# A change to a kernel

A Trainium2 kernel in raw Bass for eight cores. Each change is traced through the code before it is run; then its result is given, and at the end why.

## The inputs

From the reference program:

~~~python
kernel_name = 'mk_prb_d1_jaxref_1024_a22f3e'
def setup_inputs(seed: int = 0):
    np.random.seed(seed)
    _w = jnp.asarray
    def _L0_attn_setup():
        import jax, jax.numpy as jnp
        import numpy as np
        B, N, H = (4, 4096, 1024)
        NUM_HEADS = 16
        HEAD_DIM = H // NUM_HEADS
        EPS = 1e-05
        def _layernorm(x, g, b):
            mu = jnp.mean(x, axis=-1, keepdims=True)
            var = jnp.mean(jnp.square(x - mu), axis=-1, keepdims=True)
            return (x - mu) * jax.lax.rsqrt(var + EPS) * g + b
        key = jax.random.key(seed)
        ks = jax.random.split(key, 12)
        s = 0.02
        return {'x': jax.random.normal(ks[0], (B, N, H), dtype=jnp.float32), 'w_qkv': jax.random.normal(ks[1], (3 * H, H), dtype=jnp.float32) * s, 'b_qkv': jax.random.normal(ks[2], (3 * H,), dtype=jnp.float32) * s, 'w_g1': jax.random.normal(ks[3], (HEAD_DIM, H), dtype=jnp.float32) * s, 'b_g1': jax.random.normal(ks[4], (HEAD_DIM,), dtype=jnp.float32) * s, 'w_g2': jax.random.normal(ks[5], (H, HEAD_DIM), dtype=jnp.float32) * s, 'b_g2': jax.random.normal(ks[6], (H,), dtype=jnp.float32) * s, 'w_out': jax.random.normal(ks[7], (H, H), dtype=jnp.float32) * s, 'b_out': jax.random.normal(ks[8], (H,), dtype=jnp.float32) * s, 'ln_g': jnp.ones((H,), dtype=jnp.float32), 'ln_b': jnp.zeros((H,), dtype=jnp.float32)}
    _L0_attn_in = _L0_attn_setup()
    def _L0_ffn_setup():
        import jax, jax.numpy as jnp
        import numpy as np
        B, T, D, E, TOP_K = (4, 4096, 1024, 8, 2)
        CAPACITY_FACTOR = 1.5
        key = jax.random.key(seed)
        k1, k2, k3 = jax.random.split(key, 3)
        x = jax.random.normal(k1, (B, T, D), dtype=jnp.float32)
        Wr = jax.random.normal(k2, (E, D), dtype=jnp.float32) * 0.02
        We = jax.random.normal(k3, (E, D, D), dtype=jnp.float32) * 0.02
        return {'x': x, 'Wr': Wr, 'We': We}
    _L0_ffn_in = _L0_ffn_setup()
    _d = {
        "L0_attn_x": _L0_attn_in["x"],
        "L0_attn_w_qkv": _L0_attn_in["w_qkv"],
        "L0_attn_b_qkv": _L0_attn_in["b_qkv"],
        "L0_attn_w_g1": _L0_attn_in["w_g1"],
        "L0_attn_b_g1": _L0_attn_in["b_g1"],
        "L0_attn_w_g2": _L0_attn_in["w_g2"],
        "L0_attn_b_g2": _L0_attn_in["b_g2"],
        "L0_attn_w_out": _L0_attn_in["w_out"],
        "L0_attn_b_out": _L0_attn_in["b_out"],
        "L0_attn_ln_g": _L0_attn_in["ln_g"],
        "L0_attn_ln_b": _L0_attn_in["ln_b"],
        "L0_ffn_Wr": _L0_ffn_in["Wr"],
        "L0_ffn_We": _L0_ffn_in["We"],
    }
    _x0 = _d["L0_attn_x"]
    _d["L0_attn_x"] = jax.random.normal(jax.random.fold_in(jax.random.key(seed), 1), (8, 2048, 1024), dtype=_x0.dtype)
    del _x0
    return _d
~~~

## The kernel

This version passes the check below. Parts that the changes do not touch are left out, as marked.

~~~python
import contextlib
import numpy as np
import concourse.bass as bass
import concourse.mybir as mybir
from concourse.bass_utils import run_bass_kernel_spmd
F32 = mybir.dt.float32
BF16 = mybir.dt.bfloat16
U32 = mybir.dt.uint32
I32 = mybir.dt.int32
AF = mybir.ActivationFunctionType
ALU = mybir.AluOpType
AX = mybir.AxisListType
T = 2048
D = 1024
HC = 8
NT = 16
NB = 4
E = 8
CAP = 769
ET = 7
SURE = 4
SE = ET * 128
NSLOT = E * SE
NJE = E * ET
NV = 5
EPS = 1e-5
class Count:
# ... lines 28 to 30 left out
    def up(self, k):
        self.n += k
        return (self, self.n)
class Lane:
    def __init__(self, sem):
        self.count = Count(sem)
        self.steps = []
        self.made = []
        self.passed = {}
    def after(self, *toks):
        for tok in toks:
            if tok is None:
                continue
            c, v = tok
            if self.passed.get(c, 0) < v:
                self.passed[c] = v
                self.steps.append((None, c, v))
    def add(self, c, k):
        self.made.append((c, k))
        return c.up(k)
    def run(self, make, *toks, sig=True):
        self.after(*toks)
        if not sig:
            self.steps.append((make, None, 0))
            return None
        self.steps.append((make, self.count, 1))
        return self.add(self.count, 1)
    def move(self, slot, out, in_, *toks):
        self.after(*toks)
        self.steps.append((lambda eng: eng.dma_start(out=out, in_=in_), slot, 16))
        return self.add(slot, 16)
    def now(self):
        return (self.count, self.count.n)
# ... lines 64 to 68 left out
        self.steps, self.made = [], []
# ... lines 70 to 75 left out
        self.steps, self.made, self.passed = outer, made + self.made, known
    def play(self, eng, steps=None, vals=None):
        for make, c, v in (self.steps if steps is None else steps):
            if make is None:
                eng.wait_ge(c.sem, v)
            elif isinstance(make, tuple) and make[0] == "read":
                vals = [eng.value_load(make[1][0:1, k:k + 1]) for k in range(E)]
            elif isinstance(make, tuple):
                _, key, floor, body, skip = make
                with eng.If(vals[key] > floor):
                    self.play(eng, body, vals)
                if skip:
                    with eng.Else():
                        for d, base, k in skip:
                            if base > 0:
                                eng.wait_ge(d.sem, base)
# ... lines 92 to 96 left out
def build_nc():
    nc = bass.Bass("TRN2", target_bir_lowering=False)
    def din(n, s):
        return nc.dram_tensor(n, s, F32, kind="ExternalInput").ap()
    x_tm = din("x_tm", [T, D])
    wq_t = din("wq_t", [D, D])
    wk_t = din("wk_t", [D, D])
    wv_t = din("wv_t", [D, D])
# ... lines 105 to 107 left out
    wr_t = din("wr_t", [128, HC * E])
    we = din("we", [E, D, D])
# ... lines 110 to 115 left out
    gam_d = din("gam", [128, HC])
    bet_d = din("bet", [128, HC])
    ltri_d = din("ltri", [128, 128])
# ... lines 119 to 125 stand in the diff
        def counter(n):
            return Count(ctx.enter_context(nc.semaphore(n)))
        xnt = sb("xnt", [128, NT * D], BF16)
        vq = sb("vq", [128, NT * D], BF16)
        stage = sb("stage", [128, NT * D], BF16)
        wring = [sb(f"wr{i}", [128, HC * D], BF16) for i in range(3)]
        wlate = sb("wlate", [128, 2 * HC * D], BF16)
        wsl = [w[:] for w in wring] + [wlate[:, 0:HC * D], wlate[:, HC * D:2 * HC * D],
                                       stage[:, 0:HC * D]]
        wv3 = [w.rearrange("p (c o) -> p c o", c=HC) for w in wsl]
        xnT = xnt[:].rearrange("p (c t) -> p c t", c=HC)
        zT = xnT
        v_sb = vq[:].rearrange("p (n d) -> p n d", n=NT)
        qT = vq[:].rearrange("p (c t) -> p c t", c=HC)
        def cut(region, at, n, d=BF16):
            k = 2 if d == F32 else 1
            a = region[:, at // 2: at // 2 + n * k]
            return a.bitcast(d) if d != BF16 else a
        KB = 1024
        xf = [cut(wlate, (16 + i * 4) * KB, D, F32) for i in range(4)]
        xhi = [cut(stage, i * 2 * KB, D) for i in range(4)]
        lo = [cut(stage, (8 + i * 2) * KB, D) for i in range(2)]
# ... lines 148 to 153 stand in the diff
                                                                 c=NJE)
        nil = cut(stage, 30 * KB, D)
        qT = [cut(vq, i * 8 * KB, HC * 512).rearrange("p (c k) -> p c k", c=HC) for i in range(2)]
        n_sb = [cut(vq, (16 + i * 2) * KB, D) for i in range(8)]
        th = [cut(stage, (26 + i * 2) * KB, 512, F32) for i in range(2)]
        t1 = [cut(stage, (30 + i) * KB, 512) for i in range(2)]
# ... lines 160 to 174 stand in the diff
        wg1_sb = sb("wg1_sb", [128, HC, 64], BF16)
        wg2_sb = sb("wg2_sb", [64, D], BF16)
        wr_f = sb("wr_f", [128, HC, E], F32)
        wr_hl = sb("wr_hl", [128, HC, 2 * E], BF16)
        ident = sb("ident_sb", [128, 128], BF16)
# ... lines 180 to 187 left out
        eps_sb = sb("eps_sb", [128, 1], F32)
        half_sb = sb("half_sb", [128, 1], F32)
        warm = sb("warm", [128, 1], F32)
        bst = sb("bst", [128, 2, 2, 6], F32)
        mv = sb("mv", [128, 2, 2], F32)
# ... lines 193 to 200 stand in the diff
        nb = sb("nb", [128, 32], F32)
        zs = sb("zs", [128, 32], F32)
        mn = sb("mn", [128, HC], F32)
# ... lines 204 to 208 left out
        lr2 = sb("lr2", [128, NT, 2 * E], F32)
        lg = sb("lg", [128, NT, E], F32)
        mx = sb("mx", [128, NT, 8], F32)
        mi = sb("mi", [128, NT, 8], U32)
        ef = sb("ef", [128, 2, NT], F32)
        io_i = sb("io_i", [128, E], I32)
        io_f = sb("io_f", [128, E], F32)
        oh = sb("oh", [128, 2, NT * E], F32)
        hb = sb("hb", [128, NT * E], BF16)
# ... lines 218 to 232 stand in the diff
        prow = sb("prow", [128, 2 * NT], F32)
        pcol = sb("pcol", [128, 2 * NT], F32)
        ecol = sb("ecol", [128, 2 * NT], F32)
        i_row = sb("i_row", [128, 128], F32)
        i_col = sb("i_col", [128, NJE], F32)
        i_ii = sb("i_ii", [128, 128], I32)
        i_tt = sb("i_tt", [128, 2 * NT], I32)
        vals = sb("vals", [128, NV, 2 * NT], F32)
        w_bf = sb("w_bf", [128, 2 * NT], BF16)
# ... lines 242 to 248 stand in the diff
        with nc.psum_tensor("PS", [128, 4096], F32) as PS:
            bank = [PS[:, 512 * b: 512 * (b + 1)] for b in range(8)]
            bankh = [b.bitcast(BF16) for b in bank]
            btok = [None] * 8
            PE = Lane(ctx.enter_context(nc.semaphore("s_pe")))
            DV = Lane(ctx.enter_context(nc.semaphore("s_dv")))
            AC = Lane(ctx.enter_context(nc.semaphore("s_ac")))
            GP = Lane(ctx.enter_context(nc.semaphore("s_gp")))
            SP = Lane(ctx.enter_context(nc.semaphore("s_sp")))
            def mm(out, l, r, start, stop, *toks, sig=False):
                return PE.run(lambda e: e.matmul(out, l, r, start=start, stop=stop),
                              *toks, sig=sig)
            def tr(out, in_, *toks, sig=False):
                return PE.run(lambda e: e.transpose(out, in_, ident[:]), *toks, sig=sig)
            def act(out, in_, func, *toks, bias=0.0, scale=1.0, acc=None):
                if acc is None:
                    return AC.run(lambda e: e.activation(out, in_, func, bias=bias, scale=scale),
                                  *toks)
                return AC.run(lambda e: e.activation(out, in_, func, bias=bias, scale=scale,
                                                     accum_out=acc), *toks)
            def tcopy(lane, out, in_, *toks):
                if lane is AC:
                    return AC.run(lambda e: e.copy(out, in_), *toks)
                return lane.run(lambda e: e.tensor_copy(out, in_), *toks)
            def tt(lane, out, a, b, op, *toks):
                return lane.run(lambda e: e.tensor_tensor(out, a, b, op), *toks)
            def ts(lane, out, a, s1, op0, s2, op1, *toks):
                if op1 is None:
                    return lane.run(lambda e: e.tensor_scalar(out, a, s1, None, op0=op0), *toks)
                return lane.run(lambda e: e.tensor_scalar(out, a, s1, s2, op0=op0, op1=op1),
                                *toks)
            def stt(lane, out, a, s, b, op0, op1, *toks):
                return lane.run(lambda e: e.scalar_tensor_tensor(out, a, s, b, op0=op0, op1=op1),
                                *toks)
            def mset(lane, out, v, *toks):
                return lane.run(lambda e: e.memset(out, v), *toks)
            c_small = counter("c_small")
# ... lines 286 to 296 stand in the diff
            mset(DV, ones[:], 1.0)
# ... lines 298 to 316 stand in the diff
                    late["ltri"] = GP.move(c_smal2, ltri[:], ltri_d, stat[t])
                    for dst, src in ((bk_sb[:], bk_d), (bq_sb[:], bq_d), (bg1_sb[:], bg1_d),
                                     (bg2_sb[:], bg2_d), (gam_sb[:], gam_d), (bet_sb[:], bet_d),
# ... lines 320 to 332 stand in the diff
            t_nil = mset(GP, nil, 0.0)
            c_wg = counter("c_wg")
            def head_small():
                a = tcopy(DV, wr_hl[:, :, 0:E], wr_f[:], t_wrf)
                b = tt(DV, wr_hl[:, :, E:2 * E], wr_f[:], wr_hl[:, :, 0:E], ALU.subtract, a)
                tcopy(DV, io_f[:], io_i[:], t_iota)
# ... lines 339 to 347 stand in the diff
            lo_tok = {}
            evh = {}
            evl = {}
            trl = {}
            trh = {}
# ... lines 353 to 357 left out
            def h_stats(t):
                s = t % 2
                DV.run(lambda e: e.bn_stats(bst[:, s, 0, :], xf[t % 4][:, 0:512]),
                       x_tok[t], stat.get(t - 2))
                m = DV.run(lambda e: e.bn_stats(bst[:, s, 1, :], xf[t % 4][:, 512:1024]))
                ag[t] = DV.run(lambda e: e.bn_aggr(mv[:, s, :], bst[:, s, :, :].rearrange(
                    "p a b -> p (a b)")), m)
            def h_root(t):
                s = t % 2
                sq[t] = act(sd[:, s:s + 1], mv[:, s, 1:2], AF.Sqrt, ag[t], t_const,
                            bias=eps_sb[:, 0:1])
# ... lines 369 to 379 left out
            def h_hi(t):
# ... lines 381 to 384 left out
                xd_tok[t] = SP.move(c_xd[t % 4], xn_d[128 * t:128 * (t + 1), :], xhi[t % 4],
                                    hi_tok[t])
            def h_trans(t, src, b, dst, tok, after):
                for c in range(HC):
                    p = tr(bankh[b][:, 128 * c:128 * (c + 1)], src[:, 128 * c:128 * (c + 1)],
                           tok, btok[b], t_idn, sig=(c == HC - 1))
                btok[b] = tcopy(DV, dst, bankh[b].rearrange("p (c k) -> p c k", c=HC), p, after)
                return p, btok[b]
            def h_v(t, h):
                b = 3 + 2 * (t % 2) + h
# ... lines 395 to 401 stand in the diff
            def h_router(t):
                lgt = bank[7][:, 16 * t:16 * (t + 1)]
                for c in range(HC):
                    mm(lgt, xnT[:, c, 128 * t:128 * (t + 1)], wr_hl[:, c, :], c == 0, False,
                       t_wrlo)
                for c in range(HC):
# ... lines 408 to 428 stand in the diff
                    h_vout(s - 1, 0, *v0)
                if s + 2 < NT:
                    h_root(s + 2)
                if v1:
                    h_vout(s - 4, 1, *v1)
                if 1 <= s <= NT:
                    trl[s - 1], evl[s - 1] = h_trans(s - 1, lo[(s - 1) % 2], 2, xloT[(s - 1) % 2],
                                                     lo_tok[s - 1], rt.get(s - 3))
# ... lines 437 to 472 left out
            def r_count():
# ... lines 474 to 479 left out
                e = act(ex[:], dd[:], AF.Exp, tk["dd"])
                tk["cp"] = tcopy(DV, cpos[:], bank[7][:, 0:128], p)
                btok[7] = tk["cnt"] = tcopy(DV, cnt_i[:], bank[7][:, 128:128 + E], p)
                a = ts(DV, wt[:, 0, :], ex[:], 1.0, ALU.add, None, None, e)
                a = DV.run(lambda e: e.reciprocal(wt[:, 0, :], wt[:, 0, :]), a)
                tk["wt"] = tt(DV, wt[:, 1, :], ex[:], wt[:, 0, :], ALU.mult, a)
            piece(r_count)
            P3 = "p k n -> p (k n)"
            def r_slots():
                for k in range(2):
# ... lines 490 to 503 stand in the diff
                DV.run(lambda e: e.tensor_single_scalar(pcol_i[:], pos_i[:], 7,
                                                        ALU.arith_shift_right), a)
                a = DV.run(lambda e: e.tensor_single_scalar(prow_i[:], pos_i[:], 127,
                                                            ALU.bitwise_and))
                tcopy(DV, prow[:], prow_i[:], a)
                b = tcopy(DV, pcol[:], pcol_i[:])
                b = stt(DV, ecol[:], ef[:].rearrange(P3), float(ET), pcol[:], ALU.mult, ALU.add, b)
                tk["place"] = stt(DV, ecol[:], over[:].rearrange(P3), 1000.0, ecol[:], ALU.mult,
                                  ALU.add, b)
# ... lines 513 to 539 left out
            def r_hot():
                for v in range(NV):
                    tk["hot"] = GP.run(lambda e, v=v: e.tensor_tensor(
                        hot_v[:, :, v, :], hot_c, wide(vals[:, v, :], NJE), ALU.mult),
                        tk["hc"], tk["vals"])
            piece(r_hot)
            def r_table():
                for i in range(2 * NT):
                    p = mm(bank[7][:, 0:NV * NJE], hot_r[:, i, :],
                           hot_v[:, i, :, :].rearrange("p v c -> p (v c)"), i == 0,
# ... lines 550 to 558 stand in the diff
            w_slot = wslot_f[:, 0, :]
            wslot = {e: (3, 4, 0, 1, 5, 2)[e % 6] for e in range(E)}
            load_we(0, 3)
# ... lines 562 to 574 stand in the diff
            ex_tok = {}
            et_tok = {}
            kv_tr = {}
            kv_pe = {}
            kf_tok = {}
            def k_proj(j):
                ch, b = j // NB, j % NB
                bk = j % 3
                for c in range(HC):
                    p = mm(bank[bk], wv3[1][:, c, 128 * ch:128 * (ch + 1)],
# ... lines 585 to 614 left out
            def k_final(ch, bk, p):
                q = slice(NB * ch, NB * ch + NB)
                tok = {}
                def least():
                    a = DV.run(lambda e: e.tensor_reduce(mn[:, ch:ch + 1], nm[:, q], AX.X,
                                                         ALU.min), kf_tok.get(ch - 1))
                    tok["s"] = act(sbs[:, q], nm[:, q], AF.Exp, a, bias=mn[:, ch:ch + 1],
                                   scale=-1.0)
# ... lines 623 to 629 left out
                def add(b):
# ... lines 631 to 644 left out
            for j in range(NJ + 2):
# ... lines 646 to 651 left out
                if j < NJ:
# ... lines 653 to 655 left out
                if route and j >= 1:
                    route.pop(0)()
            for f in k_sum:
# ... lines 659 to 664 stand in the diff
            ts(DV, gam_h[:], gam_sb[:], 0.5, ALU.mult, None, None, t_small)
            t_half = ts(DV, bet_h[:], bet_sb[:], 0.5, ALU.mult, None, None, t_small)
            q_tok = {}
# ... lines 668 to 671 left out
            ntr = {}
            th_tok = {}
            zmul = {}
            qfree = {}
# ... lines 676 to 719 left out
            def a_gate(b, c):
# ... lines 721 to 724 left out
                th_tok[u] = btok[6] = act(th[g2], bank[6], AF.Tanh, p, zmul.get(u - 2),
                                          tk["hot_free"], t_bg2h, bias=bg2h_sb[:, c:c + 1],
                                          scale=0.5)
            def a_z(b, c):
                u = 8 * b + c
                g2 = u % 2
                for i in range(4):
                    p = tr(bankh[7][:, 128 * i:128 * (i + 1)],
                           n_sb[(4 * b + i) % 8][:, 128 * c:128 * (c + 1)],
                           n_tok[4 * b + i], btok[7], sig=(i == 3))
                ntr[b] = p
                btok[7] = ts(DV, t1[g2], bankh[7][:, 0:512], gam_h[:, c:c + 1], ALU.mult,
                             bet_h[:, c:c + 1], ALU.add, p, zmul.get(u - 2), t_half,
                             tk["hot_free"], t_ez)
                zmul[u] = stt(DV, zT[:, c, 512 * b:512 * (b + 1)], th[g2], 1.0, t1[g2], ALU.add,
                              ALU.mult, btok[7], th_tok[u], qfree[b])
# ... lines 741 to 748 stand in the diff
            mo_pe = {}
            st_tok = {}
            rare_tok = {}
            XE = SURE + 1
            NJT = E * XE
            BESIDE = 7
            @contextlib.contextmanager
            def where(e, floor, *lanes):
                with contextlib.ExitStack() as st:
                    for lane in lanes:
                        st.enter_context(lane.when(e, floor))
                    yield
            def fetch_rows(done, out, col, *toks):
                GP.after(*toks)
                GP.steps.append((lambda e: e.indirect_dma_start(
                    out=out, out_offset=None, in_=xn_d,
                    in_offset=bass.IndirectOffsetOnAxis(ap=tabs[:, col:col + 1], axis=0)),
                    done, 16))
                return done.up(16)
            def m_load(J):
# ... lines 769 to 787 stand in the diff
                        p = mm(bank[bk], src[:, c, :],
# ... lines 789 to 811 stand in the diff
                    pending.append((slot, q, src, toks))
                return (c_w[slot], c_w[slot].n + 64)
            def next_quarter():
                if pending:
                    slot, q, src, toks = pending.pop(0)
                    GP.move(c_w[slot], wv3[slot][:, 2 * q:2 * q + 2, :],
                            src.rearrange("(c p) o -> p c o", p=128)[:, 2 * q:2 * q + 2, :], *toks)
            c_xb = [counter(f"c_xb{i}") for i in range(4)]
            xo_tok = {}
            xb_tok = {}
# ... lines 822 to 828 stand in the diff
                e, i = J // XE, J % XE
                if J + 1 < NJT:
                    m_trans(J + 1)
# ... lines 832 to 843 stand in the diff
                        t_we[e + 6] = quarters(wslot[e], we[e + 6:e + 7, :, :].rearrange(
                            "e a b -> (e a) b"), freed[e])
# ... lines 846 to 853 stand in the diff
                        o_base(4 * k + i, freed[3 + k])
                    if J // XE == 5 + k and i < 4:
# ... lines 856 to 866 stand in the diff
                if b == 0 and u == 1:
                    m_trans(0)
                if u % 2 and b * 8 + u >= 3:
                    m_step((b * 8 + u - 3) // 2)
            for b in range(NB + 2):
                for u in range(8):
                    if b < NB:
# ... lines 874 to 879 left out
                    if 1 <= b <= NB:
                        if u % 2 == 0:
                            a_out(4 * (b - 1) + u // 2)
                        else:
                            a_norm(4 * (b - 1) + u // 2)
# ... lines 885 to 915 stand in the diff
                    for c in range(HC):
                        mm(bank[bk], zT[:, c, 128 * t:128 * (t + 1)],
                           wv3[wo_slot][:, c, 512 * h:512 * (h + 1)], c == 0, False,
# ... lines 919 to 928 stand in the diff
                return AC.move(c_y, y[128 * t:128 * (t + 1), :], xb[t], a)
            r0_tok = {}
# ... lines 931 to 942 left out
            with nc.Block() as block:
                @block.tensor
                def _(eng):
                    PE.play(eng)
                @block.vector
                def _(eng):
                    DV.play(eng)
                @block.scalar
                def _(eng):
                    AC.play(eng)
                @block.sync
                def _(eng):
                    SP.play(eng)
                @block.gpsimd
                def _(eng):
# ... lines 958 to 960 left out
def kernel(L0_attn_x, L0_attn_w_qkv, L0_attn_b_qkv, L0_attn_w_g1, L0_attn_b_g1,
# ... lines 962 to 966 left out
    def tr(a):
# ... lines 968 to 1007 left out
~~~

## The check

Each version is built for the chip and then run in the instruction-level simulator with its race detector on. The run must end, and the outputs must be finite and agree with the reference within bounds. A version can fail by a data race, a semaphore race, a deadlock, NaN or inf, wrong values, a read of memory that it has not written, or a refusal by the build. The simulator fills memory that was never written with NaN and refuses most reads of bytes that still belong to an earlier tile. The race detector takes semaphore waits and drains, with what follows from them, as order. Queue order serves between TensorE's matmuls and transposes, except in the row-tile case below; on another engine it does not order a compute instruction's write after an earlier compute instruction's read, whatever the distance. It also counts as data races, when nothing orders them, two engines on one PSUM bank and 32-partition quadrant, reads included; two matmuls from different row tiles of one tiling mode into one bank and quadrant; and two Pool instructions in which different Q7 cores both read or both write the same 16 partitions, the cores being counted from each operand's start partition. A wait on an engine's compute instruction covers its earlier compute instructions. Most reads of SBUF or PSUM bytes last written under another tensor's name are refused, padding included.

## Change 1, to the kernel above

~~~diff
--- before.py
+++ after.py
@@ -119,7 +119,7 @@
     ident_d = din("ident", [128, 128])
     y = nc.dram_tensor("y", [T, D], F32, kind="ExternalOutput").ap()
     xn_d = nc.dram_tensor("xn_d", [T, D], BF16, kind="Internal").ap()
-    eo_d = nc.dram_tensor("eo_d", [NSLOT + 128, D], BF16, kind="Internal").ap()
+    eo_d = nc.dram_tensor("eo_d", [2 * T + NSLOT, D], BF16, kind="Internal").ap()
     with contextlib.ExitStack() as ctx:
         def sb(n, s, d):
             return ctx.enter_context(nc.sbuf_tensor(n, s, d))
@@ -148,6 +148,8 @@
         xloT = [cut(stage, (12 + i * 2) * KB, D).rearrange("p (c k) -> p c k", c=HC)
                 for i in range(2)]
         xnf = [cut(stage, (16 + i * 4) * KB, D, F32) for i in range(2)]
+        wvf = [cut(wring[2 - h], 0, HC * 512, F32).rearrange("p (c o) -> p c o", c=HC)
+               for h in range(2)]
         hot_r = cut(stage, 0, 2 * NT * 128).rearrange("p (i r) -> p i r", r=128)
         hot_c = cut(stage, 8 * KB, 2 * NT * NJE).rearrange("p (i c) -> p i c", c=NJE)
         hot_v = cut(stage, 12 * KB, 2 * NT * NV * NJE).rearrange("p (i v c) -> p i v c", v=NV,
@@ -160,15 +162,13 @@
         xg = [cut(vq, i * 2 * KB, D) for i in range(8)]
         xgT = [cut(stage, (16 + i * 2) * KB, D).rearrange("p (c k) -> p c k", c=HC)
                for i in range(3)]
-        eo = [cut(stage, 22 * KB, D), cut(stage, 24 * KB, D), cut(vq, 16 * KB, D)]
-        xr = cut(vq, 18 * KB, D)
-        xrT = cut(vq, 20 * KB, D).rearrange("p (c k) -> p c k", c=HC)
-        eor = cut(vq, 22 * KB, D)
+        eo = ([cut(stage, (22 + i * 2) * KB, D) for i in range(2)]
+              + [cut(vq, (16 + i * 2) * KB, D) for i in range(4)])
         xb = ([cut(wring[1], i * 4 * KB, D, F32) for i in range(4)]
               + [cut(stage, i * 4 * KB, D, F32) for i in range(4)]
               + [cut(wring[2], i * 4 * KB, D, F32) for i in range(4)]
               + [cut(wlate, i * 4 * KB, D, F32) for i in range(4)])
-        ga_sb, gb_sb = xg[0:4], xg[4:8]
+        rows_sb = [cut(vq, i * 4 * KB, 2 * D) for i in range(4)]
         bv_sb = sb("bv_sb", [128, D], F32)
         bo_sb = bv_sb
         gh = sb("gh", [64, T], BF16)
@@ -193,8 +193,11 @@
         sd = sb("sd", [128, 2], F32)
         rs = sb("rs", [128, 2], F32)
         nmr = sb("nmr", [128, 2], F32)
-        eT = [sb(f"eT{i}", [128, 512], BF16) for i in range(3)]
-        e_sb = [sb(f"e_sb{i}", [128, 512], BF16) for i in range(2)]
+        ek = sb("ek", [128, 3 * D], BF16)
+        eT = [ek[:, 512 * i:512 * (i + 1)] for i in range(3)]
+        e_sb = [ek[:, 512 * (3 + i):512 * (4 + i)] for i in range(2)]
+        xr, eor = ek[:, 0:D], ek[:, 2 * D:3 * D]
+        xrT = ek[:, D:2 * D].rearrange("p (c k) -> p c k", c=HC)
         kv_sb = sb("kv_sb", [128, HC, 128], BF16)
         kacc = sb("kacc", [128, 128], F32)
         nm = sb("nm", [128, 32], F32)
@@ -218,15 +221,11 @@
         dd = sb("dd", [128, NT], F32)
         ex = sb("ex", [128, NT], F32)
         wt = sb("wt", [128, 2, NT], F32)
-        ctmp = sb("ctmp", [128, 2, NT * E], F32)
+        ctmp = lr2[:].rearrange("p n e -> p (n e)").rearrange("p (k m) -> p k m", k=2)
         cpos = sb("cpos", [128, NT * E], F32)
         pos = sb("pos", [128, 2, NT], F32)
         over = sb("over", [128, 2, NT], F32)
-        slot_f = sb("slot_f", [128, 2, NT], F32)
-        away = sb("away", [128, 2, NT], F32)
-        slot = sb("slot", [128, 2 * NT], U32)
         pz_i = sb("pz_i", [128, 2], I32)
-        pz_f = sb("pz_f", [128, 2], F32)
         pos_i = sb("pos_i", [128, 2 * NT], I32)
         prow_i = sb("prow_i", [128, 2 * NT], I32)
         pcol_i = sb("pcol_i", [128, 2 * NT], I32)
@@ -242,7 +241,12 @@
         w_left = sb("w_left", [128, 2 * NT], F32)
         cnt_i = sb("cnt_i", [128, E], I32)
         tok_f = sb("tok_f", [128, NJE], F32)
-        tabs = sb("tabs", [128, NJE], U32)
+        idle = sb("idle", [128, NJE], F32)
+        tok_i = i_ii[:, 0:NJE]
+        tabs = sb("tabs", [128, NJE], I32)
+        dtab = sb("dtab", [128, NJE], U32)
+        spare_i = sb("spare_i", [128, NJE], I32)
+        spare = sb("spare", [128, NJE], F32)
         wslot_f = sb("wslot_f", [128, 2, NJE], F32)
         gam_h = sb("gam_h", [128, HC], F32)
         bet_h = sb("bet_h", [128, HC], F32)
@@ -286,11 +290,11 @@
             c_smal2 = counter("c_smal2")
             c_x = [counter(f"c_x{i}") for i in range(4)]
             c_w = [counter(f"c_w{i}") for i in range(6)]
-            c_wb = counter("c_wb")
             c_xd = [counter(f"c_xd{i}") for i in range(4)]
             def load_x(t, *toks):
                 return SP.move(c_x[t % 4], xf[t % 4], x_tm[128 * t:128 * (t + 1), :], *toks)
-            x_tok = {0: load_x(0), 1: load_x(1)}
+            x_tok = {0: load_x(0)}
+            x_tok[1] = load_x(1, x_tok[0])
             t_wrf = AC.move(counter("c_wrf"), wr_f[:].rearrange("p c e -> p (c e)"), wr_t)
             mset(DV, eps_sb[:], EPS)
             mset(DV, half_sb[:], -0.5)
@@ -298,19 +302,30 @@
             t_const = mset(DV, kv_sb[:], 0.0)
             t_idn = GP.move(counter("c_idn"), ident[:], ident_d)
             tk = {}
-            act(warm[:], eps_sb[:], AF.Sqrt, t_const)
-            def w_half(slot, src, h, *toks):
-                return GP.move(c_w[slot] if h == 0 else c_wb, wv3[slot][:, :, 512 * h:512 * (h + 1)],
-                               src.rearrange("(c p) o -> p c o", p=128)[:, :, 512 * h:512 * (h + 1)],
-                               *toks)
             def w_load(slot, src, *toks):
                 return GP.move(c_w[slot], wv3[slot], src.rearrange("(c p) o -> p c o", p=128), *toks)
             t_we = {}
             def load_we(e, slot, *toks):
                 t_we[e] = w_load(slot, we[e:e + 1, :, :].rearrange("e a b -> (e a) b"), *toks)
-            t_wv = [w_half(0, wv_t, 0), w_half(0, wv_t, 1)]
-            x_tok[2] = load_x(2, t_wv[0])
-            x_tok[3] = load_x(3, x_tok[2])
+            wv_in = {}
+            t_wv = {}
+            def wv_load(lane, h, q, *toks):
+                wv_in[h, q] = lane.move(
+                    counter(f"c_wv{h}{q}"), wvf[h][:, 2 * q:2 * q + 2, :],
+                    wv_t.rearrange("(c p) o -> p c o", p=128)[:, 2 * q:2 * q + 2,
+                                                              512 * h:512 * (h + 1)], *toks)
+            def wv_cast(lane, h, c):
+                t_wv[h, c] = tcopy(lane, wv3[0][:, c, 512 * h:512 * (h + 1)], wvf[h][:, c, :],
+                                   wv_in[h, c // 2])
+            for q in range(4):
+                wv_load(AC, 0, q)
+            act(warm[:], eps_sb[:], AF.Sqrt, t_const)
+            x_tok[2] = load_x(2, wv_in[0, 3])
+            wv_load(SP, 1, 0)
+            wv_load(SP, 1, 1)
+            x_tok[3] = load_x(3)
+            wv_load(SP, 1, 2)
+            wv_load(SP, 1, 3)
             late = {}
             def head_loads(t):
                 if t == 3:
@@ -320,13 +335,15 @@
                                      (bv_sb[:], bv_d)):
                         late["small"] = SP.move(c_small, dst, src, stat[t])
                 if t == 6:
-                    late["wk"] = w_load(1, wk_t, stat[t])
+                    late["wk"] = w_load(1, wk_t, stat[t], *[t_wv[1, c] for c in range(HC)])
                 if t == NT - 1:
-                    late["wq"] = w_load(2, wq_t, stat[t])
+                    late["wq"] = w_load(2, wq_t, stat[t], *[t_wv[0, c] for c in range(HC)])
                     GP.move(c_wg, wg1_sb[:].rearrange("p c o -> p (c o)"), wg1_t)
                     late["wg"] = GP.move(c_wg, wg2_sb[:], wg2_t)
             GP.run(lambda e: e.iota(io_i[:], [[1, E]], base=0, channel_multiplier=0))
-            GP.run(lambda e: e.iota(pz_i[:], [[0, 2]], base=NSLOT, channel_multiplier=1))
+            GP.run(lambda e: e.iota(pz_i[:], [[0, 2]], base=0, channel_multiplier=2))
+            GP.run(lambda e: e.iota(spare_i[:], [[128, NJE]], base=2 * T + 1,
+                                    channel_multiplier=1))
             GP.run(lambda e: e.iota(i_ii[:], [[1, 128]], base=0, channel_multiplier=0))
             t_iota = GP.run(lambda e: e.iota(i_tt[:].rearrange("p (k n) -> p k n", k=2),
                                              [[0, 2], [1, NT]], base=0, channel_multiplier=0))
@@ -339,9 +356,12 @@
                 tcopy(DV, i_row[:], i_ii[:])
                 tcopy(DV, i_col[:], i_ii[:, 0:NJE])
                 tcopy(DV, vals[:, 1, :], i_tt[:])
-                DV.run(lambda e: e.tensor_scalar(vals[:, 0, :], pz_i[:, 0:1].broadcast_to(
-                    [128, 2 * NT]), float(NSLOT), None, op0=ALU.subtract))
-                return b, tcopy(DV, pz_f[:], pz_i[:])
+                tcopy(DV, spare[:], spare_i[:])
+                for k in range(2):
+                    a = DV.run(lambda e, k=k: e.tensor_scalar(
+                        vals[:, 0, NT * k:NT * (k + 1)], pz_i[:, 0:1].broadcast_to([128, NT]),
+                        float(k + 1), None, op0=ALU.add))
+                return b, a
             stat = {}
             xnf_tok = {}
             hi_tok = {}
@@ -395,7 +415,7 @@
                 for c in range(HC):
                     p = mm(bank[b], xnT[:, c, 128 * t:128 * (t + 1)],
                            wv3[0][:, c, 512 * h:512 * (h + 1)], c == 0, c == HC - 1,
-                           t_wv[h], evh[t], btok[b], sig=(c == HC - 1))
+                           t_wv[h, c], evh[t], btok[b], sig=(c == HC - 1))
                 return b, p
             def h_vout(t, h, b, p):
                 v_tok[t] = btok[b] = tcopy(AC, v_sb[:, t, 512 * h:512 * (h + 1)], bank[b], p)
@@ -408,21 +428,35 @@
                     rt[t] = mm(lgt[:, 0:E], xloT[t % 2][:, c, :], wr_hl[:, c, 0:E], False,
                                c == HC - 1, evl[t], sig=(c == HC - 1))
             h_stats(0)
+            wv_cast(DV, 0, 0)
+            wv_cast(AC, 0, 1)
             h_root(0)
             h_norm(0)
-            h_stats(1)
-            h_root(1)
-            t_wrlo, t_iof = head_small()
+            wv_cast(AC, 0, 3)
             for s in range(NT + 4):
                 if s < NT:
                     h_hi(s)
+                if s == 0:
+                    wv_cast(DV, 0, 2)
+                    h_stats(1)
+                    h_root(1)
+                    wv_cast(DV, 0, 4)
+                    wv_cast(AC, 0, 5)
+                    trh[0], evh[0] = h_trans(0, xhi[0], 0, xnT[:, :, 0:128], hi_tok[0], None)
+                    wv_cast(DV, 0, 6)
+                    wv_cast(AC, 0, 7)
+                if s == 1:
+                    t_wrlo, t_iof = head_small()
+                if s in (2, 3):
+                    for c in range(4 * s - 8, 4 * s - 4):
+                        wv_cast(AC, 1, c)
                 if s + 2 < NT:
                     h_stats(s + 2)
                 if s + 1 < NT:
                     h_norm(s + 1)
                 v0 = h_v(s - 1, 0) if 1 <= s <= NT else None
                 v1 = h_v(s - 4, 1) if s >= 4 else None
-                if s < NT:
+                if 1 <= s < NT:
                     trh[s], evh[s] = h_trans(s, xhi[s % 4], s % 2,
                                              xnT[:, :, 128 * s:128 * (s + 1)], hi_tok[s], None)
                 if v0:
@@ -490,14 +524,9 @@
                     tk["ct"] = tt(DV, ctmp[:, k, :], oh[:, k, :], cpos[:], ALU.mult, tk["cp"])
                 a = DV.run(lambda e: e.reduce_sum(
                     pos[:].rearrange(P3),
-                    ctmp[:].rearrange("p k (n e) -> p (k n) e", e=E), axis=AX.X), tk["ct"])
+                    ctmp.rearrange("p k (n e) -> p (k n) e", e=E), axis=AX.X), tk["ct"])
                 tk["pos"] = a
                 b = tk["ov"] = ts(DV, over[:], pos[:], float(CAP), ALU.is_ge, None, None, a)
-                c = stt(DV, slot_f[:], ef[:], float(SE), pos[:], ALU.mult, ALU.add)
-                d = ts(DV, away[:], slot_f[:], -1.0, ALU.mult, pz_f[:, 0:1], ALU.add, c, t_iof)
-                d = tt(DV, away[:], away[:], over[:], ALU.mult, d, b)
-                d = tt(DV, slot_f[:], slot_f[:], away[:], ALU.add, d)
-                tk["si"] = tcopy(DV, slot[:], slot_f[:].rearrange(P3), d)
             piece(r_slots)
             def r_place():
                 a = tcopy(DV, pos_i[:], pos[:].rearrange(P3), tk["pos"])
@@ -550,9 +579,14 @@
                            i == 2 * NT - 1, tk["hot"], btok[7], sig=(i == 2 * NT - 1))
                 tk["hot_free"] = p
                 got = [bank[7][:, v * NJE:(v + 1) * NJE] for v in range(NV)]
-                a = tcopy(DV, tok_f[:], got[0], p)
-                a = stt(DV, tok_f[:], got[1], 128.0, tok_f[:], ALU.mult, ALU.add, a)
-                tk["tab"] = tcopy(DV, tabs[:], tok_f[:], a)
+                a = ts(DV, tok_f[:], got[0], -1.0, ALU.add, None, None, p)
+                a = stt(DV, tok_f[:], got[1], 256.0, tok_f[:], ALU.mult, ALU.add, a)
+                b = ts(DV, idle[:], tok_f[:], 0.0, ALU.is_lt, None, None, a)
+                a = tt(DV, tok_i, tok_f[:], idle[:], ALU.add, b)
+                tk["tab"] = DV.run(lambda e: e.tensor_single_scalar(
+                    tabs[:], tok_i, 1, ALU.arith_shift_right), a)
+                b = tt(DV, idle[:], idle[:], spare[:], ALU.mult, a)
+                tk["dst"] = tt(DV, dtab[:], tok_f[:], idle[:], ALU.add, b)
                 a = tcopy(DV, wslot_f[:, 0, :], got[2])
                 a = tt(DV, wslot_f[:, 1, :], got[3], wslot_f[:, 0, :], ALU.add, a)
                 btok[7] = tk["tw"] = tt(DV, wslot_f[:, 0, :], got[4], wslot_f[:, 1, :], ALU.add, a)
@@ -562,13 +596,13 @@
             load_we(1, 4)
             load_we(2, 0, v_tok[NT - 1])
             c_ez = counter("c_ez")
-            for e in range(E):
-                t_ez = SP.move(
-                    c_ez, eo_d[e * SE + 128 * SURE:(e + 1) * SE, :].rearrange(
-                        "(k p) d -> p k d", p=128),
-                    nil.rearrange("p (o d) -> p o d", o=1).broadcast_to([128, ET - SURE, D]),
-                    t_nil, stat[NT - 1])
-            t_ez = SP.move(c_ez, eo_d[NSLOT:NSLOT + 128, :], nil)
+            def clear_rows():
+                for q in range(4):
+                    tk["clear"] = SP.move(
+                        c_ez, eo_d[q * T // 2:(q + 1) * T // 2, :].rearrange(
+                            "(k p) d -> p k d", p=128),
+                        nil.rearrange("p (o d) -> p o d", o=1).broadcast_to([128, 8, D]),
+                        t_nil, kv_pe[20 + q])
             t_v = v_tok[NT - 1]
             NJ = HC * NB
             nb_tok = {}
@@ -659,6 +693,8 @@
                 f()
             t_kv = kf_tok[HC - 1]
             load_we(3, 1, kv_pe[NJ - 1])
+            clear_rows()
+            t_ez = tk["clear"]
             t_bo = SP.move(counter("c_bo"), bo_sb[:], bo_d, t_kv)
             r_table()
             load_we(4, 5, tk["hot_free"])
@@ -741,8 +777,8 @@
             bg2h_sb = bg2_sb
             t_bg2h = ts(DV, bg2h_sb[:], bg2_sb[:], 0.5, ALU.mult, None, None, t_small)
             c_xg = [counter(f"c_xg{i}") for i in range(8)]
-            c_eo = [counter(f"c_eo{i}") for i in range(3)]
-            c_er = counter("c_er")
+            c_eo = [counter(f"c_eo{i}") for i in range(6)]
+            r_mark = warm
             xg_tok = {}
             xtr = {}
             xgt_tok = {}
@@ -769,19 +805,25 @@
                 xg_tok[J] = fetch_rows(c_xg[J % 8], xg[J % 8], (J // XE) * ET + J % XE, tk["tab"],
                                        xtr.get(J - 8), ao_pe[NT - 5 if J % 8 < 4 else NT - 1],
                                        *[xd_tok[t] for t in range(NT - 4, NT)])
-            def m_turn(bk, src, dst, got, *free):
+            def m_turn(bk, lane, src, dst, got, *free):
                 for c in range(HC):
                     p = tr(bankh[bk][:, 128 * c:128 * (c + 1)], src[:, 128 * c:128 * (c + 1)],
                            got, btok[bk], sig=(c == HC - 1))
-                a = btok[bk] = tcopy(AC, dst, bankh[bk].rearrange("p (c k) -> p c k", c=HC), p,
+                a = btok[bk] = tcopy(lane, dst, bankh[bk].rearrange("p (c k) -> p c k", c=HC), p,
                                      *free)
                 return p, a
             def m_trans(J):
-                xtr[J], xgt_tok[J] = m_turn(J % 2, xg[J % 8], xgT[J % 3], xg_tok[J],
+                xtr[J], xgt_tok[J] = m_turn(J % 2, AC, xg[J % 8], xgT[J % 3], xg_tok[J],
                                             mo_pe.get(J - 3))
-            def m_rows(e, i, pair, src, ready, out, done, free):
-                col = e * ET + i
-                w = w_slot[:, col:col + 1]
+            def put_rows(done, src, col, *toks):
+                GP.after(*toks)
+                GP.steps.append((lambda e: e.indirect_dma_start(
+                    out=eo_d, out_offset=bass.IndirectOffsetOnAxis(ap=dtab[:, col:col + 1], axis=0),
+                    in_=src, in_offset=None), done, 16))
+                return done.up(16)
+            def m_rows(e, i, pair, src, ready, out, free):
+                w = w_slot[:, e * ET + i:e * ET + i + 1]
+                got = []
                 for h in range(2):
                     bk = 2 + 2 * pair + h
                     for c in range(HC):
@@ -789,23 +831,31 @@
                                wv3[wslot[e]][:, c, 512 * h:512 * (h + 1)], c == 0, c == HC - 1,
                                t_we[e], ready, btok[bk], sig=(c == HC - 1))
                     half = out[:, 512 * h:512 * (h + 1)]
-                    if h == 0:
-                        a = btok[bk] = ts(DV, half, bank[bk], w, ALU.mult, None, None, p, tk["tw"],
-                                          free)
+                    if h == 0 or i >= SURE:
+                        a = ts(DV, half, bank[bk], w, ALU.mult, None, None, p, tk["tw"], *free)
                     else:
-                        b = btok[bk] = act(half, bank[bk], AF.Copy, p, tk["tw"], free, scale=w)
-                return p, SP.move(done, eo_d[e * SE + 128 * i:e * SE + 128 * (i + 1), :], out, a, b)
+                        a = act(half, bank[bk], AF.Copy, p, tk["tw"], *free, scale=w)
+                    btok[bk] = a
+                    got.append(a)
+                return p, got
+            out_tok = {}
             def m_out(J):
                 pair = 1 if J < 3 else J % 2 if J < BESIDE else J % 3
-                mo_pe[J], st_tok[J] = m_rows(J // XE, J % XE, pair, xgT[J % 3], xgt_tok[J],
-                                             eo[J % 3], c_eo[J % 3],
-                                             st_tok.get(J - 3, ntr[NB - 2] if J == 2 else None))
+                mo_pe[J], out_tok[J] = m_rows(J // XE, J % XE, pair, xgT[J % 3], xgt_tok[J],
+                                              eo[J % 6], [st_tok.get(J - 6), ntr[NB - 2] if
+                                                          2 <= J < 6 else None, t_ez])
+            def m_put(J):
+                st_tok[J] = put_rows(c_eo[J % 6], eo[J % 6], (J // XE) * ET + J % XE, tk["dst"],
+                                     t_ez, *out_tok[J])
             def m_rare(e, i, pair):
-                got = fetch_rows(counter(f"c_r{e}_{i}"), xr, e * ET + i, rare_tok.get("tr"), ntr[NB - 2])
-                tr_pe, ready = m_turn(0, xr, xrT, got, rare_tok.get("pe"), ntr[NB - 2])
-                rare_tok["tr"] = tr_pe
-                rare_tok["pe"], rare_tok["st"] = m_rows(e, i, pair, xrT, ready, eor, c_er,
-                                                        rare_tok.get("st", ntr[NB - 2]))
+                got = fetch_rows(counter(f"c_r{e}_{i}"), xr, e * ET + i, rare_tok.get("tr"),
+                                 kv_pe[NJ - 1])
+                rare_tok["tr"], ready = m_turn(0, DV, xr, xrT, got, rare_tok.get("pe"),
+                                               kv_pe[NJ - 1])
+                rare_tok["pe"], out = m_rows(e, i, pair, xrT, ready, eor,
+                                             [rare_tok.get("st"), kv_pe[NJ - 1]])
+                put = put_rows(counter(f"c_s{e}_{i}"), eor, e * ET + i, tk["dst"], t_ez, *out)
+                rare_tok["st"] = mset(GP, r_mark[:], 0.0, put)
             pending = []
             def quarters(slot, src, *toks):
                 for q in range(4):
@@ -822,7 +872,7 @@
             def o_base(t, *toks):
                 xb_tok[t] = SP.move(c_xb[t // 4], xb[t], x_tm[128 * t:128 * (t + 1), :], *toks)
             def o_bias(t):
-                xo_tok[t] = tt(GP, xb[t], xb[t], bo_sb[:], ALU.add, xb_tok[t // 4 * 4 + 3], t_bo)
+                xo_tok[t] = tt(DV, xb[t], xb[t], bo_sb[:], ALU.add, xb_tok[t // 4 * 4 + 3], t_bo)
             freed = {}
             wo = {}
             def m_step(J):
@@ -832,12 +882,12 @@
                 if i < SURE:
                     m_out(J)
                 else:
-                    with where(e, 128 * SURE, PE, DV, AC, SP):
+                    with where(e, 128 * SURE, PE, DV):
                         m_out(J)
                         pair = (J + 1) % 2 if J < BESIDE else (J + 1) % 3
-                        with where(e, 128 * (SURE + 1), PE, DV, AC, SP, GP):
+                        with where(e, 128 * (SURE + 1), PE, DV, GP):
                             m_rare(e, SURE + 1, pair)
-                            with where(e, 128 * (SURE + 2), PE, DV, AC, SP, GP):
+                            with where(e, 128 * (SURE + 2), PE, DV, GP):
                                 m_rare(e, SURE + 2, pair)
                     freed[e] = PE.now()
                     if e + 6 < E:
@@ -846,8 +896,9 @@
                     elif e + 6 == E:
                         wo["slot"] = wslot[e]
                         wo["tok"] = quarters(wslot[e], wo_t, freed[e])
-                if J + 7 < NJT and J >= 1:
-                    m_load(J + 7)
+                m_put(J)
+                if J + 8 < NJT:
+                    m_load(J + 8)
                 next_quarter()
                 for k in range(4):
                     if J // XE == 4 + k and i < 4:
@@ -856,11 +907,9 @@
                         o_bias(4 * k + i)
             def m_beside(b, u):
                 if b == 0 and u == 0:
-                    for lane in (PE, DV, AC, SP, GP):
+                    for lane in (PE, DV, GP):
                         lane.after(tk["cnt"])
                         lane.read(cnt_i)
-                    for J in range(4):
-                        m_load(J)
                 if b == 0 and u == 7:
                     for J in range(4, 8):
                         m_load(J)
@@ -885,31 +934,25 @@
                     if b >= NB:
                         m_beside(b - NB, u)
                 if b == NB - 1:
-                    load_we(5, 2, qfree[NB - 1])
+                    for J in range(4):
+                        m_load(J)
+                    t_we[5] = quarters(2, we[5:6, :, :].rearrange("e a b -> (e a) b"),
+                                       qfree[NB - 1])
+                    next_quarter()
+                    next_quarter()
             t_z = zmul[8 * NB - 1]
             for J in range(BESIDE, NJT):
                 m_step(J)
             wo_slot, t_wo = wo["slot"], wo["tok"]
-            t_st = [st_tok[NJT - 1], st_tok[NJT - 2], st_tok[NJT - 3], rare_tok["st"]]
-            t_rows = PE.now()
-            c_ga = [counter(f"c_ga{i}") for i in range(4)]
-            c_gb = [counter(f"c_gb{i}") for i in range(4)]
+            t_st = [st_tok[NJT - 1 - i] for i in range(6)] + [rare_tok["st"]]
+            c_rows = [counter(f"c_rows{i}") for i in range(4)]
             c_y = counter("c_y")
-            ga = {}
-            gb = {}
+            r_tok = {}
             rows_pe = {}
-            def gather(done, dst, col, *toks):
-                GP.after(*toks)
-                GP.steps.append((lambda e: e.indirect_dma_start(
-                    out=dst, out_offset=None, in_=eo_d,
-                    in_offset=bass.IndirectOffsetOnAxis(ap=slot[:, col:col + 1], axis=0)),
-                    done, 16))
-                return done.up(16)
             def o_rows(t):
-                i = t % 4
-                ga[t] = gather(c_ga[i], ga_sb[i], t, t_rows, tk["si"], t_ez, rows_pe.get(t - 4),
-                               r0_tok.get(t - 4), *t_st)
-                gb[t] = gather(c_gb[i], gb_sb[i], NT + t)
+                r_tok[t] = SP.move(c_rows[t % 4], rows_sb[t % 4], eo_d[256 * t:256 * (t + 1), :]
+                                   .rearrange("(p k) d -> p (k d)", k=2),
+                                   rows_pe.get(t - 4), r0_tok.get(t - 4), *t_st)
             def o_proj(t):
                 for h in range(2):
                     bk = 2 * (t % 4) + h
@@ -919,10 +962,11 @@
                            t_wo, t_z, btok[bk])
             def o_add(t):
                 s = t % 4
-                r0_tok[t] = tt(DV, xb[t], ga_sb[s], xb[t], ALU.add, ga[t], xo_tok[t])
+                r0_tok[t] = tt(DV, xb[t], rows_sb[s][:, 0:D], xb[t], ALU.add, r_tok[t], xo_tok[t])
                 for h in range(2):
-                    p = mm(bank[2 * s + h], ident[:], gb_sb[s][:, 512 * h:512 * (h + 1)], False,
-                           True, gb[t], sig=(h == 1))
+                    p = mm(bank[2 * s + h], ident[:],
+                           rows_sb[s][:, D + 512 * h:D + 512 * (h + 1)], False, True, r_tok[t],
+                           sig=(h == 1))
                 rows_pe[t] = p
                 a = tt(DV, xb[t], PS[:, 1024 * s:1024 * (s + 1)], xb[t], ALU.add, p, r0_tok[t])
                 btok[2 * s] = btok[2 * s + 1] = a
~~~

### Trace

1. Hunks in order.
- `eo_d` grows to `2*T + NSLOT` = 11264 rows.
- `wvf[h]` is an fp32 view of `wring[2-h]`.
- `eo` has 6 slots, `rows_sb` lies on `xg`, and `xr`/`xrT`/`eor` move into `ek` over `eT`/`e_sb`.
- `ctmp` aliases `lr2`. The slot tables go; `idle`, `dtab`, `spare` arrive, and `tok_i` lies on `i_ii`.
- Wv is loaded as fp32 by the AC and SP queues and cast by DV and AC. x loads, `head_small` and the first head steps move.
- `r_table` computes a source and a destination row. `clear_rows` zeroes rows 0..4095.
- `m_turn` takes a lane (AC for `m_trans`, DV for `m_rare`). `m_rows` uses DV for both halves when `i >= SURE`. `put_rows` scatters from GP. `where` drops AC and SP.
- `m_load` runs 8 ahead, expert 5 is loaded in quarters, and `o_bias` moves to DV. The final gathers become plain SP loads.

2. Do the row numbers hold? `vals[:, 0]` is 2p+1 or 2p+2, at most 256, which bf16 holds exactly. `tok_f` = 2p + k + 256n = 2·(128n+p) + k. The shift by 1 gives the token, and the read `"(p k) d -> p (k d)"` at 256t picks rows 256t+2p+k. An empty place gives -1, so `tok_i` = 0 and the destination is -1 + 4097 + p + 128·col, at most 11263. That is in range, and each row is distinct.

3. Head: is Wv complete before use? Even c of h=0 is cast on DV and odd c on AC, all by s=0, and `h_v(0, 0)` is at s=1. h=1 is cast at s=2,3, and `h_v(0, 1)` is at s=4. Each matmul waits `t_wv[h, c]`. Slot 1 is overwritten by wk only after all `t_wv[1, c]`, slot 2 by wq after all `t_wv[0, c]`. Source and destination of the HWDGE loads are both fp32, so there is no cast. `h_stats(1)` and `h_root(1)` precede `h_norm(1)`, and `head_small` comes before the first router.

4. `ctmp` over `lr2`: the writer waits `tk["cp"]`, whose PE count follows the one-hot data made from the logits. `tok_i` over `i_ii`: its readers in `head_small` are much earlier DV work, with waits in between. `idle` is rewritten after `a`, its reader. These three close.

5. Clear against scatter: four moves on `c_ez` total 64, `t_ez` is the last, and `put_rows` waits it. `t1` over `nil` waits it too. Four ranges of 1024 rows are 8·128 each.

6. Skipped tiles: `m_put(4)` runs even where `m_out(4)` does not. `eo[4]` then holds older `n_sb` bytes of the same tensor `vq`, written and finite, and they go to spare rows. On `c_eo`, a skipped tile loses its wait for `st_tok[J-6]`, but the next wait on that slot asks for the full sum of both puts. The final waits cover all six counters.

7. `rows_sb` over `xg` without the old `t_rows`: is the last transpose, J=39, ordered if `m_out(39)` is skipped? `m_trans(39)` is issued on PE before the matmuls of 38. `out_tok[38]` waits those, put 38 waits that, and SP waits `st_tok[38]`. Closed there.

8. Bank tokens across a skipped block. A 5th tile runs only if the expert's count exceeds 512. `btok` is updated while tracing the body, whether it runs or not. With AC gone from `where`, those tokens are now DV counts. If skipped, the Else side raises the DV count after `wait_ge(d.sem, base)` on DV's own counter. The details are in left-out lines, but `skip` lists what that lane made. So a skipped DV token no longer proves that an earlier AC reader of the bank has ended.

9. Output banks first: bank 5 at J=9. The rare pair is (10)%3 = 1 and the previous AC reader is J=7. The next user, J=10, waits `xgt_tok[10]`, an AC copy issued after act(7) and act(8), so the AC wait covers it.

10. Now bank 0, which `m_rare` turns through with `m_turn(0, DV, ...)`. For odd J=9: at step 9, `m_trans(10)` uses bank 0 and AC copy(10) reads it; then the skipped rare body sets `btok[0]` to DV. The next use is `m_trans(12)` at step 11, after `m_out(10)` on PE waited `xgt_tok[10]`. That is ordered.

11. Even J=14 (e=2, i=4):
- Step 13: `m_trans(14)`, bank 0; AC copy(14) reads bank 0, and `btok[0]` = AC copy(14).
- Step 14: `m_trans(15)`, bank 1, waits `btok[1]` = AC copy(13), which comes before copy(14) on AC. Then the block is traced: `m_out(14)` waits `xgt_tok[14]` only inside, and the rare turns set `btok[0]` to DV.
- Step 15: `m_trans(16)` writes bank 0, waiting `xg_tok[16]` and `btok[0]`, the DV count.

With expert 2's count at most 512, PE skips its only wait for copy(14).

12. Could another wait cover copy(14)? `xg_tok[16]` was issued at step 8 after `xtr[8]`. `m_out(13)` waits `xgt_tok[13]` and output-bank tokens of older tiles. DV in step 13 waits PE's matmuls, `tk["tw"]`, `st_tok[7]` and `t_ez`; in step 14 it only counts up. `o_bias` is not active before J=25. `mo_pe.get(13)` holds AC, not PE. Nothing printed orders AC's read of bank 0 before PE's new transposes. In the old form the rare copy was on AC and AC took the Else, so its token covered copy(14).

13. Is the skip taken? J=4, 14, 24, 34 belong to experts 0, 2, 4, 6. 4096 choices over 8 experts average 512, so at least one of these four at or below 512 is very likely. J=4 sits beside attention work whose waits may hide it; 14 and 24 have no such cover. The Trainium skill's page on PSUM says that two engines on one bank and quadrant collide, reads included.

14. Other places: the rare body needs a count above 640, unlikely here; its GP `mset` on `r_mark` waits the put, so the count carries it. Whether `e_sb` is used after the K phase stands in left-out lines. `t_we[5]` asks for 16+64, and its last two quarters are popped at J=0 and 1, well before J=25.

15. Weighing: tables, aliases and the final loads hold. The fault met first is the lost AC order on bank 0 after a skipped fifth tile of an even expert, so the forecast is a race between the AC copy and the PE transposes. The remaining doubt is the actual counts and the left-out `when` lines.

Verdict before the run: it fails with a data race (chance of passing: 14 in 100).

### Result

The version failed with a data race.

~~~text
PsumBankConflict: PSUM bank conflict (core 0): PE WRITE(PS) and the earlier Activation READ(PS) both use PSUM bank 0, partitions 0-31, and nothing orders them: the earlier instruction is Activation instruction #279 and engine PE is only synchronized with Activation instructions through #277.
Prior Instruction I-6256 : ACT TensorCopy out=[dt.bfloat16@stage_set+8192:[[16384, 128], [1, 1024]]] in=[dt.bfloat16@PS_set:[[8192, 128], [1, 1024]]]  update:S[s_ac]++1
Current Instruction I-3231 :  PE Matmult out=[dt.bfloat16@PS_set:[[8192, 128], [1, 128]]] in=[dt.bfloat16@ident_sb_set:[[128, 128], [1, 128]], dt.bfloat16@vq_set+2048:[[16384, 128], [1, 128]]] start_tensor_calc=True stop_tensor_calc=True is_transpose=True tile_size=(128, 128) tile_position=(0, 0) 
~~~

## Trying a fix

Steps 11 to 13 found it. `stage_set+8192` is `xgT[0]` and `vq_set+2048` is `xg[2]`, so copy(24), Activation #279, meets the transposes of `m_trans(26)`. #277 is copy(23), which `m_out(23)` waited. PE needs copy(J - 2) outside the skipped block.

~~~diff
--- before.py
+++ after.py
@@ -814,4 +814,5 @@
                 return p, a
             def m_trans(J):
+                PE.after(xgt_tok.get(J - 2))
                 xtr[J], xgt_tok[J] = m_turn(J % 2, AC, xg[J % 8], xgT[J % 3], xg_tok[J],
                                             mo_pe.get(J - 3))
~~~

Every `m_trans` copy runs on AC outside the blocks, so its count is always reached before PE reuses the bank; no cycle arises, since copy(J - 2) needs only older PE work. Output banks get their AC order from `xgt_tok`, and for the final projection from `btok[1]`, copy(39). What remains is a later fault in the row scatters, the skipped-tile counts or the final loads, and the left-out `when` lines. A pass is more likely than not. Chance of passing: 76 in 100.

The patched version passed the check.

The run confirms that ordering PE after copy(J - 2) closes the reported conflict, and it reports no second fault on the paths it executed; the patched version was not run on a chip. The patch cures the fault. It gives up no allowed overlap, since that copy reads the bank about to be written, and keeps the whole change. Making PE wait on `xgt_tok[J]` before `where` in `m_step` would also serve. The output banks' order was reasoned before the run, and the patched version passed. There the try's mention of copy(39) is too wide: act(38) reads bank 7 and comes after copy(39) on AC, so for bank 7 the final projection has its order from `btok[7]`, which the block of tile 39 does not replace.

## Why change 1 failed

When a bank token is replaced, the new token or some other wait of the next user must imply that the earlier reader has ended, on the skipped path too. Bank 0 had neither after the skipped fifth tile of expert 4. Before the change, the rare copy was on AC and AC took part in the skip, so the replacing token was a count of the reader's own engine, raised in the Else only after `wait_ge(d.sem, base)`, and that wait covers the earlier copy. The Trainium skill's PSUM page says that the hardware does not arbitrate such a collision, so a chip is exposed as well. Whether the two overlap in time there was not run.

The trace in hindsight. Steps 11 and 12 decided it and hold, though worked on tiles 14 and 16; the message fits 24 and 26, and step 13 had named 24. The addresses alone also fit tiles 0 and 2, but no skippable block is traced between those. The result settles that expert 4's fifth tile was skipped. It leaves open whether 4 or 34 was skipped. The skip's behaviour in step 8 rested partly on left-out lines, and step 13's count was an estimate. Step 9's finding that `xgt_tok[10]` covers the output banks holds on recount, and the patched version passed without a change to those banks.

To carry over. When work inside a conditionally skipped block moves to another engine, check each PSUM bank token it overwrites: on the skipped path the new engine's count, or another wait that the next user of the bank always performs, must still imply that the earlier reader of that bank has finished.
